# A change to a kernel

A Trainium2 kernel in Tile for eight cores. Each change is traced through the code before it is run; then its result is given, and at the end why.

## The inputs

From the reference program:

~~~python
kernel_name = 'mk_seq_preln_d1_jaxref_r4_85e362'
_drawn_inputs = setup_float32
def setup_float32(seed: int=0):
    np.random.seed(seed)
    _w = jnp.asarray
    def _L0_attn_setup():
        import jax, jax.numpy as jnp
        import numpy as np
        B, S, D, H = (2, 512, 256, 16)
        HD = D // H
        key = jax.random.key(0)
        ks = jax.random.split(key, 5)
        return {'x': jax.random.normal(ks[0], (B, S, D), dtype=jnp.float32), 'qkv_w': jax.random.normal(ks[1], (3 * D, D), dtype=jnp.float32) * (1.0 / np.sqrt(D)), 'qkv_b': jax.random.normal(ks[2], (3 * D,), dtype=jnp.float32) * 0.02, 'proj_w': jax.random.normal(ks[3], (D, D), dtype=jnp.float32) * (1.0 / np.sqrt(D)), 'proj_b': jax.random.normal(ks[4], (D,), dtype=jnp.float32) * 0.02}
    _L0_attn_in = _L0_attn_setup()
    def _L0_ffn_setup():
        import jax, jax.numpy as jnp
        import numpy as np
        FP8_MAX = 448.0
        key = jax.random.key(0)
        k_x, k_w, k_b = jax.random.split(key, 3)
        B, S, IN, OUT = (4, 2048, 256, 256)
        x = jax.random.normal(k_x, (B, S, IN), dtype=jnp.float32)
        w_fp32 = jax.random.normal(k_w, (OUT, IN), dtype=jnp.float32)
        weight_fp8 = w_fp32.astype(jnp.float8_e4m3fn).astype(jnp.float32)
        bias = jax.random.normal(k_b, (OUT,), dtype=jnp.float32)
        input_scale = jnp.ones((1,), dtype=jnp.float32)
        weight_scale = jnp.ones((1,), dtype=jnp.float32)
        return {'x': x, 'weight_fp8': weight_fp8, 'bias': bias, 'input_scale': input_scale, 'weight_scale': weight_scale}
    _L0_ffn_in = _L0_ffn_setup()
    _d = {'L0_attn_x': _L0_attn_in['x'], 'L0_attn_qkv_w': _L0_attn_in['qkv_w'], 'L0_attn_qkv_b': _L0_attn_in['qkv_b'], 'L0_attn_proj_w': _L0_attn_in['proj_w'], 'L0_attn_proj_b': _L0_attn_in['proj_b'], 'L0_ffn_weight_fp8': _L0_ffn_in['weight_fp8'], 'L0_ffn_bias': _L0_ffn_in['bias'], 'L0_ffn_input_scale': _L0_ffn_in['input_scale'], 'L0_ffn_weight_scale': _L0_ffn_in['weight_scale']}
    _x0 = _d['L0_attn_x']
    _d['L0_attn_x'] = jax.random.normal(jax.random.fold_in(jax.random.key(0), 1), (16, 512, 256), dtype=_x0.dtype)
    del _x0
    return _d
def setup_float32(seed=0):
    import zlib
    import numpy as np
    out = dict(_drawn_inputs(seed))
    spreads = {}
    factors = {}
    for name, (base, spread) in spreads.items():
        noise = np.random.default_rng([zlib.crc32(name.encode()), seed]).standard_normal(out[name].shape)
        drawn = base * np.exp(spread * noise) if base else spread * noise
        out[name] = jnp.asarray(drawn.astype(out[name].dtype))
    for name, factor in factors.items():
        out[name] = (out[name] * factor).astype(out[name].dtype)
    return out
def setup_inputs():
    return {k: jnp.asarray(v).astype(jnp.bfloat16) for k, v in setup_float32(0).items()}
~~~

## The kernel

This version passes the check below.

~~~python
from contextlib import ExitStack
import numpy as np
import concourse.bass as bass
from concourse import mybir
from concourse.masks import make_identity
F32 = mybir.dt.float32
I32 = mybir.dt.int32
BF16 = mybir.dt.bfloat16
ALU = mybir.AluOpType
ACTF = mybir.ActivationFunctionType
P = 128
S = 512
D = 256
H = 16
NB = 2
NT = S // P
GROUPS = [list(range(8))]
CHUNKS = [(0, 0, 2), (0, 2, 2), (1, 0, 2), (1, 2, 1), (1, 3, 1)]
def input_shard_spec():
    return {"L0_attn_x": (("core_a", "core_b", "hbm"), None, None)}
def kernel(tc, ins, outs):
    nc = tc.nc
    eng = mybir.EngineType
    with ExitStack() as es:
        const = es.enter_context(tc.sbuf_pool(name="const", bufs=1))
        every = [const.tile([P, 8, nq * D], BF16, name=f"every{c}") for c, (_, _, nq) in enumerate(CHUNKS)]
        cc = es.enter_context(
            tc.collective(replica_groups=GROUPS, shared_outs=[e[:] for e in every], sems=len(CHUNKS))
        )
        es.enter_context(tc.manual_schedule(engines={eng.PE, eng.Activation, eng.DVE, eng.Pool}))
        body(tc, nc, es, const, ins, outs[0], every, cc)
def body(tc, nc, es, const, ins, out, every, cc):
    work = es.enter_context(tc.sbuf_pool(name="work", bufs=2))
    small = es.enter_context(tc.sbuf_pool(name="small", bufs=4))
    ptp = es.enter_context(tc.sbuf_pool(name="ptp", bufs=6))
    psS = es.enter_context(tc.psum_pool(name="psS", bufs=3))
    psO = es.enter_context(tc.psum_pool(name="psO", bufs=1))
    psM = es.enter_context(tc.psum_pool(name="psM", bufs=1))
    x_d = ins["L0_attn_x"]
    bt = const.tile([P, P], BF16, name="bt")
    nc.vector.memset(bt[:], 0.0)
    x_sb = [const.tile([P, NT, D], BF16, name=f"x{b}") for b in range(NB)]
    wqkv = const.tile([P, 6, D], BF16, name="wqkv")
    wp = const.tile([P, 2, D], BF16, name="wp")
    wf = const.tile([P, 2, D], BF16, name="wf")
    w_d = ins["L0_attn_qkv_w"].rearrange("(c p) d -> p c d", p=P)
    xr = [x_d[b].rearrange("(p t) d -> p t d", p=P) for b in range(NB)]
    qb = ins["L0_attn_qkv_b"]
    nc.sync.dma_start(out=x_sb[0][:, 0:2, :], in_=xr[0][:, 0:2, :])
    nc.scalar.dma_start(out=wqkv[:, 0:4:2, :], in_=w_d[:, 0:4:2, :])
    nc.scalar.dma_start(out=wqkv[:, 1:4:2, :], in_=w_d[:, 1:4:2, :])
    nc.sync.dma_start(out=x_sb[0][:, 2:4, :], in_=xr[0][:, 2:4, :])
    nc.scalar.dma_start(out=wqkv[:, 4:6, :], in_=w_d[:, 4:6, :])
    for par in range(2):
        nc.sync.dma_start(
            out=bt[par:4:2, :].rearrange("G (i e) -> G i e", i=4)[:, :, 16 * par : 16 * par + 16],
            in_=qb[0:D].rearrange("(G i q e) -> q G i e", G=2, i=4, q=2)[par],
        )
    nc.sync.dma_start(out=bt[32:36, :], in_=qb[D : 3 * D].rearrange("(k p) -> k p", p=P))
    nc.sync.dma_start(out=wp[:], in_=ins["L0_attn_proj_w"].rearrange("(c p) d -> p c d", p=P))
    nc.sync.dma_start(out=wf[:], in_=ins["L0_ffn_weight_fp8"].rearrange("(c p) d -> p c d", p=P))
    pb_row = const.tile([1, 2, D], BF16, name="pb_row")
    nc.sync.dma_start(out=pb_row[:, 0, :], in_=ins["L0_attn_proj_b"].rearrange("(o d) -> o d", o=1))
    nc.sync.dma_start(out=pb_row[:, 1, :], in_=ins["L0_ffn_bias"].rearrange("(o d) -> o d", o=1))
    sc_in = const.tile([P, 2], BF16, name="sc_in")
    for i, n in enumerate(("L0_ffn_input_scale", "L0_ffn_weight_scale")):
        nc.sync.dma_start(out=sc_in[:, i : i + 1], in_=ins[n].rearrange("(o d) -> o d", o=1).to_broadcast([P, 1]))
    nc.sync.dma_start(out=x_sb[1][:], in_=xr[1])
    ident = const.tile([P, P], BF16, name="ident")
    make_identity(nc, ident[:])
    nhalf = const.tile([P, 8], F32, name="nhalf")
    nc.gpsimd.memset(nhalf[:], -0.5)
    zeros = const.tile([P, 272], BF16, name="zeros")
    nc.gpsimd.memset(zeros[:], 0.0)
    ones = const.tile([P, P], BF16, name="ones")
    nc.gpsimd.memset(ones[:], 1.0)
    wqT = const.tile([P, 2, 4, 4, 32], BF16, name="wqT")
    nc.vector.memset(wqT[:], 0.0)
    vaug = [const.tile([P, NT, H, 17], BF16, name=f"vaug{b}") for b in range(NB)]
    for b in range(NB):
        nc.vector.memset(vaug[b][:].rearrange("p t h i -> p (t h) i")[:, :, 16], 1.0)
    wkT = const.tile([P, 2, D], BF16, name="wkT")
    wvT = const.tile([P, 2, D], BF16, name="wvT")
    wpT = const.tile([P, 2, D], BF16, name="wpT")
    wfT = const.tile([P, 2, D], BF16, name="wfT")
    qT = [const.tile([P, 4, S], BF16, name=f"qT{b}") for b in range(NB)]
    kT = [const.tile([P, 2, S], BF16, name=f"kT{b}") for b in range(NB)]
    xn = [const.tile([P, NT, D], BF16, name=f"xn{b}") for b in range(NB)]
    xnT = [const.tile([P, 2, S], BF16, name=f"xnT{b}") for b in range(NB)]
    xb = [const.tile([P, NT, D], F32, name=f"xb{b}") for b in range(NB)]
    A = [const.tile([P, NT, D], BF16, name=f"A{b}") for b in range(NB)]
    R = const.tile([P, NB, 4, NT, 4], F32, name="R")
    bqk = const.tile([P, 36], F32, name="bqk")
    bv = const.tile([P, 2], BF16, name="bv")
    bias_bc = const.tile([P, 2, D], F32, name="bias_bc")
    cs = const.tile([P, 1], F32, name="cs")
    rin = const.tile([P, 1], F32, name="rin")
    def ps(pool, tag, shape, dt=F32):
        return pool.tile(shape, dt, name=tag, tag=tag)
    def norm_stats(srcs, mv):
        sts = [small.tile([P, 6], F32, name="st") for _ in srcs]
        for st, s in zip(sts, srcs):
            nc.vector.bn_stats(out=st[:], in_=s)
        for i, st in enumerate(sts):
            nc.vector.bn_aggr(out=mv[:, i, :], in_=st[:])
    def rstd(mv, rs, n):
        ve = small.tile([P, n], F32, name="ve")
        nc.vector.tensor_scalar_add(ve[:], mv[:, :, 1], 1e-5)
        nc.gpsimd.tensor_tensor(out=rs, in0=ve[:], in1=nhalf[:, :n], op=ALU.pow)
    mv0 = [const.tile([P, 2, 2], F32, name=f"mv0_{i}") for i in range(4)]
    rs0 = [const.tile([P, 2], F32, name=f"rs0_{i}") for i in range(4)]
    def ln_stats(b, hf):
        i = 2 * b + hf
        norm_stats([x_sb[b][:, 2 * hf + u, :] for u in range(2)], mv0[i])
        rstd(mv0[i], rs0[i][:], 2)
    def ln_norm(b, hf):
        i = 2 * b + hf
        for u in range(2):
            nc.vector.tensor_scalar(
                out=xn[b][:, 2 * hf + u, :], in0=x_sb[b][:, 2 * hf + u, :], scalar1=mv0[i][:, u, 0:1],
                scalar2=rs0[i][:, u : u + 1], op0=ALU.subtract, op1=ALU.mult,
            )
    def ln_norm_pool(b, hf):
        i = 2 * b + hf
        nm = const.tile([P, 2], F32, name=f"nm{i}")
        nc.gpsimd.tensor_tensor(out=nm[:], in0=mv0[i][:, :, 0], in1=rs0[i][:], op=ALU.mult)
        nc.gpsimd.tensor_scalar(out=nm[:], in0=nm[:], scalar1=-1.0, scalar2=0.0, op0=ALU.mult, op1=ALU.add)
        for u in range(2):
            nc.gpsimd.tensor_scalar(
                out=xn[b][:, 2 * hf + u, :], in0=x_sb[b][:, 2 * hf + u, :], scalar1=rs0[i][:, u : u + 1],
                scalar2=nm[:, u : u + 1], op0=ALU.mult, op1=ALU.add,
            )
    def ln_T(b, ts, pool, tag):
        pt = ps(pool, tag, [P, 2, len(ts) * P], BF16)
        for u, t in enumerate(ts):
            for k in range(2):
                nc.tensor.transpose(pt[:, k, u * P : (u + 1) * P], xn[b][:, t, k * P : (k + 1) * P], ident[:])
        nc.vector.tensor_copy(xnT[b][:, :, ts[0] * P : (ts[-1] + 1) * P], pt[:])
    def proj_mm(dst, b, w, c0, n):
        kind, g = w
        for k in range(2):
            lhsT = wqT[:, k, g].rearrange("p i e -> p (i e)") if kind == "q" else wkT[:, k, g * P : (g + 1) * P]
            nc.tensor.matmul(
                dst, lhsT=lhsT, rhs=xnT[b][:, k, c0 : c0 + n], start=(k == 0), stop=(k == 1), skip_group_check=True
            )
    def proj_dst(b, w, c0, n):
        kind, g = w
        return (qT if kind == "q" else kT)[b][:, g, c0 : c0 + n], (bqk[:, g : g + 1] if kind == "q" else bqk[:, 32 + g : 33 + g])
    def qk(b, items):
        pq = ps(psM, "m", [P, S])
        o = 0
        for w, c0, n in items:
            proj_mm(pq[:, o : o + n], b, w, c0, n)
            o += n
        o = 0
        for w, c0, n in items:
            dst, bias = proj_dst(b, w, c0, n)
            nc.vector.tensor_scalar_add(dst, pq[:, o : o + n], bias)
            o += n
    def vproj(b, hf, pool=psM, tag="m"):
        pv = ps(pool, tag, [P, 2, D])
        for u in range(2):
            for k in range(2):
                t = 2 * hf + u
                nc.tensor.matmul(
                    pv[:, u, :], lhsT=xnT[b][:, k, t * P : (t + 1) * P], rhs=wvT[:, k, :], start=(k == 0),
                    stop=(k == 1), skip_group_check=True,
                )
        nc.vector.tensor_copy(
            vaug[b][:, 2 * hf : 2 * hf + 2, :, 0:16], pv[:].rearrange("p t (h i) -> p t h i", i=16)
        )
    def w_T(pt, w, cs_):
        for k in range(2):
            for i, c in enumerate(cs_):
                nc.tensor.transpose(pt[:, k, i, :], w[:, c, k * P : (k + 1) * P], ident[:])
    def wpf_T():
        pt = ps(psM, "m", [P, 2, 2, 2, P], BF16)
        w_T(pt[:, 0], wp, (0, 1))
        w_T(pt[:, 1], wf, (0, 1))
        for i, wT in enumerate((wpT, wfT)):
            nc.vector.tensor_copy(wT[:].rearrange("p k e -> p (k e)"), pt[:, i].rearrange("p k c e -> p (k c e)"))
    rows = const.tile([1, 2, D], BF16, name="rows")
    rhi = const.tile([1, D], F32, name="rhi")
    def bias_rows():
        pv = ps(psM, "m", [1, D])
        for k in range(2):
            nc.tensor.matmul(pv[:], lhsT=bv[:, k : k + 1], rhs=wpT[:, k, :], start=(k == 0), stop=(k == 1))
        nc.vector.tensor_add(rhi[:], pv[:], pb_row[:, 0, :])
        nc.vector.tensor_copy(rows[:, 0, :], rhi[:])
        nc.vector.tensor_sub(rows[:, 1, :], rhi[:], rows[:, 0, :])
        sin32 = const.tile([P, 1], F32, name="sin32")
        nc.vector.tensor_copy(sin32[:], sc_in[:, 0:1])
        nc.vector.tensor_mul(cs[:], sc_in[:, 0:1], sc_in[:, 1:2])
        nc.vector.reciprocal(rin[:], sin32[:])
    def bias_all():
        pb = ps(psM, "m", [P, 2, D])
        for i, (lo, hi) in enumerate(((rows[:, 0, :], rows[:, 1, :]), (pb_row[:, 1, :], None))):
            nc.tensor.matmul(pb[:, i, :], lhsT=ones[0:1, :], rhs=lo, start=True, stop=hi is None, skip_group_check=True)
            if hi is not None:
                nc.tensor.matmul(pb[:, i, :], lhsT=ones[0:1, :], rhs=hi, start=False, stop=True, skip_group_check=True)
        nc.vector.tensor_copy(bias_bc[:], pb[:])
        for b in range(NB):
            nc.gpsimd.tensor_tensor(
                out=xb[b][:], in0=x_sb[b][:], in1=bias_bc[:, 0:1, :].to_broadcast([P, NT, D]), op=ALU.add
            )
    rounds = []
    for c, (b, q0, nq) in enumerate(CHUNKS):
        kn = 4 // nq
        for g in range(4):
            for k0 in range(0, NT, kn):
                rounds.append((c, b, q0, nq, g, list(range(k0, k0 + kn))))
    NR = len(rounds)
    s_tiles, p_tiles = {}, {}
    o_tile = [None]
    def scores(r):
        c, b, q0, nq, g, kts = rounds[r]
        ts = [ps(psS, "s", [P, 2, len(kts), nq * P]) for _ in range(2)]
        s_tiles[r] = ts
        for ki, kt in enumerate(kts):
            for j in range(4):
                nc.tensor.matmul(
                    ts[j // 2][:, j % 2, ki, :], lhsT=kT[b][32 * j : 32 * j + 32, g // 2, kt * P : (kt + 1) * P],
                    rhs=qT[b][32 * j : 32 * j + 32, g, q0 * P : (q0 + nq) * P], start=True, stop=True,
                    skip_group_check=True,
                )
    def exps(r):
        p_tiles[r] = []
        for t in s_tiles.pop(r):
            pT = ptp.tile(list(t.shape), BF16, name="pT", tag="pT")
            nc.scalar.activation(pT[:], t[:], ACTF.Exp, scale=0.25)
            p_tiles[r].append(pT)
    def pv(r):
        c, b, q0, nq, g, kts = rounds[r]
        if kts[0] == 0:
            o = ps(psO, "o", [P, nq, 4, 17])
            o_tile[0] = o
            nc.tensor.matmul(
                o[:].rearrange("p a b c -> p (a b c)"), lhsT=zeros[:, 0:P], rhs=zeros[:, 0 : nq * 68], start=True,
                stop=False, skip_group_check=True,
            )
        o = o_tile[0]
        pts = p_tiles.pop(r)
        for j in range(4):
            for ki, kt in enumerate(kts):
                for q in range(nq):
                    nc.tensor.matmul(
                        o[:, q, j, :], lhsT=pts[j // 2][:, j % 2, ki, q * P : (q + 1) * P],
                        rhs=vaug[b][:, kt, 8 * (g // 2) + 2 * j + g % 2, :], start=False, stop=(kt == NT - 1), skip_group_check=True,
                    )
        if kts[-1] == NT - 1:
            rr = R[:, b, g, q0 : q0 + nq, :]
            nc.vector.reciprocal(rr, o[:, :, :, 16])
            nc.vector.tensor_tensor(
                out=A[b][:, q0 : q0 + nq, P * (g // 2) : P * (g // 2) + P].rearrange("p t (j s i) -> p t j s i", s=2, i=16)[
                    :, :, :, g % 2, :
                ],
                in0=o[:, :, :, 0:16], in1=rr.unsqueeze(3).to_broadcast([P, nq, 4, 16]), op=ALU.mult,
            )
    def post(c):
        b, q0, nq = CHUNKS[c]
        n = nq * P
        aT = work.tile([P, 2, n], BF16, name=f"aT{nq}")
        x1 = work.tile([P, nq, D], F32, name=f"x1{nq}")
        x1b = work.tile([P, nq, D], F32, name=f"x1b{nq}")
        y = work.tile([P, nq, D], F32, name=f"y{nq}")
        cc_ = work.tile([P, nq, D], F32, name=f"c{nq}")
        xq = work.tile([P, nq, D], BF16, name=f"xq{nq}")
        xqT = work.tile([P, 2, n], BF16, name=f"xqT{nq}")
        res = const.tile([P, nq, D], BF16, name=f"res{c}")
        def transposes(src, t0):
            pt = ps(psM, "m", [P, 2, n], BF16)
            for u in range(nq):
                for k in range(2):
                    nc.tensor.transpose(pt[:, k, u * P : (u + 1) * P], src[:, t0 + u, k * P : (k + 1) * P], ident[:])
            return pt
        def linear(lT, wT):
            pp = ps(psM, "m", [P, nq, D])
            for u in range(nq):
                for k in range(2):
                    nc.tensor.matmul(
                        pp[:, u, :], lhsT=lT[:, k, u * P : (u + 1) * P], rhs=wT[:, k, :], start=(k == 0),
                        stop=(k == 1), skip_group_check=True,
                    )
            return pp
        def s1():
            pt = transposes(A[b], q0)
            nc.vector.tensor_copy(aT[:], pt[:])
        mv = small.tile([P, nq, 2], F32, name=f"mv{nq}")
        rs = small.tile([P, nq], F32, name=f"rs{nq}")
        rs2 = small.tile([P, nq], F32, name=f"rsb{nq}")
        def s2():
            pp = linear(aT, wpT)
            nc.vector.tensor_add(x1[:], pp[:], xb[b][:, q0 : q0 + nq, :])
            norm_stats([x1[:, u, :] for u in range(nq)], mv)
            rstd(mv, rs[:], nq)
            nc.gpsimd.tensor_tensor(
                out=x1b[:], in0=x1[:], in1=bias_bc[:, 1:2, :].to_broadcast([P, nq, D]), op=ALU.add
            )
        def s3():
            nc.vector.tensor_scalar_mul(rs2[:], rs[:], rin[:])
            for u in range(nq):
                nc.vector.tensor_scalar(
                    out=y[:, u, :], in0=x1[:, u, :], scalar1=mv[:, u, 0:1], scalar2=rs2[:, u : u + 1],
                    op0=ALU.subtract, op1=ALU.mult,
                )
            nc.vector.tensor_scalar(
                out=cc_[:].bitcast(I32), in0=y[:].bitcast(I32), scalar1=0x7F800000, scalar2=0x00400000,
                op0=ALU.bitwise_and, op1=ALU.bitwise_or,
            )
            nc.vector.tensor_scalar(
                out=cc_[:], in0=cc_[:], scalar1=1.5 * 2.0**-6, scalar2=2.0**20, op0=ALU.max, op1=ALU.mult
            )
        def s4():
            e = nc.vector if c == len(CHUNKS) - 1 else nc.gpsimd
            e.tensor_tensor(out=y[:], in0=y[:], in1=cc_[:], op=ALU.add)
            e.tensor_tensor(out=xq[:], in0=y[:], in1=cc_[:], op=ALU.subtract)
        def s5():
            pt = transposes(xq, 0)
            nc.vector.tensor_scalar(out=xqT[:], in0=pt[:], scalar1=448.0, scalar2=-448.0, op0=ALU.min, op1=ALU.max)
        def s6():
            pp = linear(xqT, wfT)
            nc.vector.scalar_tensor_tensor(
                out=res[:], in0=pp[:], scalar=cs[:], in1=x1b[:], op0=ALU.mult, op1=ALU.add
            )
            inc = cc.remote_dma_broadcast_einops(
                every[c][:], res[:].rearrange("p t d -> p (t d)"), remote_sem=cc.sems[c], repeat="R p f -> S p R f"
            )
            cc.wait_inc(cc.sems[c], inc, acquire=[every[c][:]])
            dst = out.rearrange("(r b) (p t) d -> b p r t d", b=NB, p=P)[b][:, :, q0 : q0 + nq, :]
            nc.sync.dma_start(out=dst.rearrange("p r t d -> p r (t d)"), in_=every[c][:])
        return [s1, s2, s3, s4, s5, s6]
    for G in range(2):
        pt = ps(psS, "s", [P, 2, 2, P], BF16)
        w_T(pt, wqkv, (G, 2 + G))
        for par in range(2):
            nc.scalar.copy(
                wqT[:, :, 2 * G + par, :, 16 * par : 16 * par + 16],
                pt[:, :, 0, :].rearrange("p k (i s e) -> p k i s e", i=4, s=2)[:, :, :, par, :],
            )
        nc.scalar.copy(wkT[:, :, G * P : (G + 1) * P], pt[:, :, 1, :])
    ln_stats(0, 0)
    ln_norm(0, 0)
    ln_stats(0, 1)
    ln_T(0, (0, 1), psM, "m")
    pbt = ps(psO, "o", [P, 36], BF16)
    nc.tensor.transpose(pbt[:], bt[0:36, :], ident[0:36, 0:36])
    nc.scalar.copy(bqk[:], pbt[:])
    nc.scalar.copy(bv[:], pbt[:, 34:36])
    pq = ps(psS, "s", [P, 2, S])
    proj_mm(pq[:, 0, 0:D], 0, ("q", 0), 0, D)
    proj_mm(pq[:, 1, 0:D], 0, ("k", 0), 0, D)
    dst, bias = proj_dst(0, ("k", 0), 0, D)
    nc.scalar.activation(dst, pq[:, 1, 0:D], ACTF.Identity, bias=bias)
    dst, bias = proj_dst(0, ("q", 0), 0, D)
    nc.vector.tensor_scalar_add(dst, pq[:, 0, 0:D], bias)
    ln_norm(0, 1)
    pt = ps(psS, "s", [P, 2, 2, P], BF16)
    w_T(pt, wqkv, (4, 5))
    nc.scalar.copy(wvT[:].rearrange("p k e -> p (k e)"), pt[:].rearrange("p k c e -> p (k c e)"))
    scores(0)
    ln_T(0, (2, 3), psM, "m")
    def f(fn, *args):
        return lambda: fn(*args)
    q, k = (lambda g: ("q", g)), (lambda g: ("k", g))
    fill = {r: [] for r in range(NR + 40)}
    def later(r, fn, *args):
        fill[r].append(lambda: fn(*args))
    pre = {0: [f(qk, 0, [(k(0), D, D), (q(1), 0, D)])]}
    later(0, vproj, 0, 0, psO, "o")
    later(1, qk, 0, [(k(1), 0, S)])
    later(2, vproj, 0, 1)
    later(2, qk, 0, [(q(2), 0, D), (q(3), 0, D)])
    later(4, qk, 0, [(q(0), D, D), (q(1), D, D)])
    later(5, qk, 0, [(q(2), D, D), (q(3), D, D)])
    later(6, wpf_T)
    later(7, bias_rows)
    later(8, bias_all)
    later(4, ln_stats, 1, 0)
    later(5, ln_norm_pool, 1, 0)
    later(6, ln_stats, 1, 1)
    later(7, ln_norm_pool, 1, 1)
    later(11, ln_T, 1, (0, 1, 2, 3), psM, "m")
    later(12, qk, 1, [(k(0), 0, S)])
    later(14, qk, 1, [(q(0), 0, D), (q(1), 0, D)])
    later(15, vproj, 1, 0)
    later(16, vproj, 1, 1)
    later(17, qk, 1, [(k(1), 0, S)])
    later(18, qk, 1, [(q(2), 0, D), (q(3), 0, D)])
    later(19, qk, 1, [(q(0), D, D), (q(1), D, D)])
    later(20, qk, 1, [(q(2), D, D), (q(3), D, D)])
    at = [(9, 10, 11, 12, 13, 14), (17, 18, 19, 20, 21, 22), (25, 26, 27, 28, 29, 30), (29, 30, 31, 32, 33, 34)]
    for c in range(len(CHUNKS) - 1):
        for r, fn in zip(at[c], post(c)):
            fill[r].insert(0, fn)
    for r in range(NR):
        exps(r)
        for fn in pre.get(r, []):
            fn()
        if r + 1 < NR:
            scores(r + 1)
        fs = fill.pop(r)
        for fn in fs[:1]:
            fn()
        if r > 0:
            pv(r - 1)
        for fn in fs[1:]:
            fn()
    pv(NR - 1)
    rest = [fn for r in sorted(fill) for fn in fill[r]]
    for fn in rest + post(len(CHUNKS) - 1):
        fn()
~~~

## The check

Each version is built for the chip and then run in the instruction-level simulator with its race detector on. The run must end, and the outputs must be finite and agree with the reference within bounds. A version can fail by a data race, a semaphore race, a deadlock, NaN or inf, wrong values, a read of memory that it has not written, or a refusal by the build. The simulator fills memory that was never written with NaN and refuses most reads of bytes that still belong to an earlier tile. Tile gives a tile its slot at its first write; tiles of one tag take their slots in the order in which the code first writes them, while other ready work may be reordered; a deadlock over slots is found when the kernel is built.

## Change 1, to the kernel above

~~~diff
--- before.py
+++ after.py
@@ -38,7 +38,7 @@
     psM = es.enter_context(tc.psum_pool(name="psM", bufs=1))
     x_d = ins["L0_attn_x"]
     bt = const.tile([P, P], BF16, name="bt")
-    nc.vector.memset(bt[:], 0.0)
+    nc.gpsimd.memset(bt[:], 0.0)
     x_sb = [const.tile([P, NT, D], BF16, name=f"x{b}") for b in range(NB)]
     wqkv = const.tile([P, 6, D], BF16, name="wqkv")
     wp = const.tile([P, 2, D], BF16, name="wp")
@@ -75,10 +75,11 @@
     ones = const.tile([P, P], BF16, name="ones")
     nc.gpsimd.memset(ones[:], 1.0)
     wqT = const.tile([P, 2, 4, 4, 32], BF16, name="wqT")
+    nc.gpsimd.memset(wqT[:, 0, 0, 0, 0:2], 0.0)
     nc.vector.memset(wqT[:], 0.0)
-    vaug = [const.tile([P, NT, H, 17], BF16, name=f"vaug{b}") for b in range(NB)]
+    vaug = [const.tile([P, NT, H, 32], BF16, name=f"vaug{b}") for b in range(NB)]
     for b in range(NB):
-        nc.vector.memset(vaug[b][:].rearrange("p t h i -> p (t h) i")[:, :, 16], 1.0)
+        nc.vector.memset(vaug[b][:, :, :, 16:32], 1.0)
     wkT = const.tile([P, 2, D], BF16, name="wkT")
     wvT = const.tile([P, 2, D], BF16, name="wvT")
     wpT = const.tile([P, 2, D], BF16, name="wpT")
@@ -104,9 +105,8 @@
         for i, st in enumerate(sts):
             nc.vector.bn_aggr(out=mv[:, i, :], in_=st[:])
     def rstd(mv, rs, n):
-        ve = small.tile([P, n], F32, name="ve")
-        nc.vector.tensor_scalar_add(ve[:], mv[:, :, 1], 1e-5)
-        nc.gpsimd.tensor_tensor(out=rs, in0=ve[:], in1=nhalf[:, :n], op=ALU.pow)
+        nc.gpsimd.tensor_scalar(out=rs, in0=mv[:, :, 1], scalar1=1.0, scalar2=1e-5, op0=ALU.mult, op1=ALU.add)
+        nc.gpsimd.tensor_tensor(out=rs, in0=rs, in1=nhalf[:, :n], op=ALU.pow)
     mv0 = [const.tile([P, 2, 2], F32, name=f"mv0_{i}") for i in range(4)]
     rs0 = [const.tile([P, 2], F32, name=f"rs0_{i}") for i in range(4)]
     def ln_stats(b, hf):
@@ -152,6 +152,13 @@
         for w, c0, n in items:
             proj_mm(pq[:, o : o + n], b, w, c0, n)
             o += n
+        (k0, g0), c0, n = items[0]
+        if len(items) == 2 and items[1][0] == (k0, g0 + 1) and k0 == "q":
+            nc.vector.tensor_tensor(
+                out=qT[b][:, g0 : g0 + 2, c0 : c0 + n], in0=pq[:].rearrange("p (g n) -> p g n", g=2),
+                in1=bqk[:, g0 : g0 + 2].unsqueeze(2).to_broadcast([P, 2, n]), op=ALU.add,
+            )
+            return
         o = 0
         for w, c0, n in items:
             dst, bias = proj_dst(b, w, c0, n)
@@ -232,10 +239,10 @@
     def pv(r):
         c, b, q0, nq, g, kts = rounds[r]
         if kts[0] == 0:
-            o = ps(psO, "o", [P, nq, 4, 17])
+            o = ps(psO, "o", [P, nq, 4, 32])
             o_tile[0] = o
             nc.tensor.matmul(
-                o[:].rearrange("p a b c -> p (a b c)"), lhsT=zeros[:, 0:P], rhs=zeros[:, 0 : nq * 68], start=True,
+                o[:].rearrange("p a b c -> p (a b c)"), lhsT=zeros[:, 0:P], rhs=zeros[:, 0 : nq * P], start=True,
                 stop=False, skip_group_check=True,
             )
         o = o_tile[0]
@@ -291,13 +298,14 @@
         def s2():
             pp = linear(aT, wpT)
             nc.vector.tensor_add(x1[:], pp[:], xb[b][:, q0 : q0 + nq, :])
+        def s2b():
             norm_stats([x1[:, u, :] for u in range(nq)], mv)
             rstd(mv, rs[:], nq)
+            nc.gpsimd.tensor_tensor(out=rs2[:], in0=rs[:], in1=rin[:].to_broadcast([P, nq]), op=ALU.mult)
             nc.gpsimd.tensor_tensor(
                 out=x1b[:], in0=x1[:], in1=bias_bc[:, 1:2, :].to_broadcast([P, nq, D]), op=ALU.add
             )
         def s3():
-            nc.vector.tensor_scalar_mul(rs2[:], rs[:], rin[:])
             for u in range(nq):
                 nc.vector.tensor_scalar(
                     out=y[:, u, :], in0=x1[:, u, :], scalar1=mv[:, u, 0:1], scalar2=rs2[:, u : u + 1],
@@ -328,7 +336,7 @@
             cc.wait_inc(cc.sems[c], inc, acquire=[every[c][:]])
             dst = out.rearrange("(r b) (p t) d -> b p r t d", b=NB, p=P)[b][:, :, q0 : q0 + nq, :]
             nc.sync.dma_start(out=dst.rearrange("p r t d -> p r (t d)"), in_=every[c][:])
-        return [s1, s2, s3, s4, s5, s6]
+        return [s1, s2, s2b, s3, s4, s5, s6]
     for G in range(2):
         pt = ps(psS, "s", [P, 2, 2, P], BF16)
         w_T(pt, wqkv, (G, 2 + G))
@@ -339,73 +347,74 @@
             )
         nc.scalar.copy(wkT[:, :, G * P : (G + 1) * P], pt[:, :, 1, :])
     ln_stats(0, 0)
+    ln_stats(0, 1)
     ln_norm(0, 0)
-    ln_stats(0, 1)
-    ln_T(0, (0, 1), psM, "m")
+    pt = ps(psS, "s", [P, 2, 2, P], BF16)
+    w_T(pt, wqkv, (4, 5))
+    nc.scalar.copy(wvT[:].rearrange("p k e -> p (k e)"), pt[:].rearrange("p k c e -> p (k c e)"))
     pbt = ps(psO, "o", [P, 36], BF16)
     nc.tensor.transpose(pbt[:], bt[0:36, :], ident[0:36, 0:36])
     nc.scalar.copy(bqk[:], pbt[:])
     nc.scalar.copy(bv[:], pbt[:, 34:36])
-    pq = ps(psS, "s", [P, 2, S])
-    proj_mm(pq[:, 0, 0:D], 0, ("q", 0), 0, D)
-    proj_mm(pq[:, 1, 0:D], 0, ("k", 0), 0, D)
+    ln_T(0, (0, 1), psM, "m")
+    pk = ps(psS, "s", [P, S])
+    pq = ps(psS, "s", [P, S])
+    proj_mm(pk[:, 0:D], 0, ("k", 0), 0, D)
+    proj_mm(pq[:, 0:D], 0, ("q", 0), 0, D)
     dst, bias = proj_dst(0, ("k", 0), 0, D)
-    nc.scalar.activation(dst, pq[:, 1, 0:D], ACTF.Identity, bias=bias)
+    nc.scalar.activation(dst, pk[:, 0:D], ACTF.Identity, bias=bias)
     dst, bias = proj_dst(0, ("q", 0), 0, D)
-    nc.vector.tensor_scalar_add(dst, pq[:, 0, 0:D], bias)
+    nc.vector.tensor_scalar_add(dst, pq[:, 0:D], bias)
     ln_norm(0, 1)
-    pt = ps(psS, "s", [P, 2, 2, P], BF16)
-    w_T(pt, wqkv, (4, 5))
-    nc.scalar.copy(wvT[:].rearrange("p k e -> p (k e)"), pt[:].rearrange("p k c e -> p (k c e)"))
+    ln_T(0, (2, 3), psM, "m")
     scores(0)
-    ln_T(0, (2, 3), psM, "m")
     def f(fn, *args):
         return lambda: fn(*args)
     q, k = (lambda g: ("q", g)), (lambda g: ("k", g))
     fill = {r: [] for r in range(NR + 40)}
-    def later(r, fn, *args):
-        fill[r].append(lambda: fn(*args))
+    tail = {r: [] for r in range(NR + 40)}
     pre = {0: [f(qk, 0, [(k(0), D, D), (q(1), 0, D)])]}
-    later(0, vproj, 0, 0, psO, "o")
-    later(1, qk, 0, [(k(1), 0, S)])
-    later(2, vproj, 0, 1)
-    later(2, qk, 0, [(q(2), 0, D), (q(3), 0, D)])
-    later(4, qk, 0, [(q(0), D, D), (q(1), D, D)])
-    later(5, qk, 0, [(q(2), D, D), (q(3), D, D)])
-    later(6, wpf_T)
-    later(7, bias_rows)
-    later(8, bias_all)
-    later(4, ln_stats, 1, 0)
-    later(5, ln_norm_pool, 1, 0)
-    later(6, ln_stats, 1, 1)
-    later(7, ln_norm_pool, 1, 1)
-    later(11, ln_T, 1, (0, 1, 2, 3), psM, "m")
-    later(12, qk, 1, [(k(0), 0, S)])
-    later(14, qk, 1, [(q(0), 0, D), (q(1), 0, D)])
-    later(15, vproj, 1, 0)
-    later(16, vproj, 1, 1)
-    later(17, qk, 1, [(k(1), 0, S)])
-    later(18, qk, 1, [(q(2), 0, D), (q(3), 0, D)])
-    later(19, qk, 1, [(q(0), D, D), (q(1), D, D)])
-    later(20, qk, 1, [(q(2), D, D), (q(3), D, D)])
-    at = [(9, 10, 11, 12, 13, 14), (17, 18, 19, 20, 21, 22), (25, 26, 27, 28, 29, 30), (29, 30, 31, 32, 33, 34)]
+    fill[0] += [f(vproj, 0, 0, psO, "o")]
+    fill[1] += [f(qk, 0, [(k(1), 0, S)])]
+    fill[2] += [f(vproj, 0, 1)]
+    tail[2] += [f(qk, 0, [(q(2), 0, D), (q(3), 0, D)])]
+    fill[4] += [f(qk, 0, [(q(0), D, D), (q(1), D, D)])]
+    fill[5] += [f(qk, 0, [(q(2), D, D), (q(3), D, D)])]
+    fill[6] += [wpf_T]
+    fill[7] += [bias_rows]
+    fill[8] += [bias_all]
+    tail[3] += [f(ln_stats, 1, 0)]
+    tail[4] += [f(ln_norm_pool, 1, 0)]
+    tail[5] += [f(ln_stats, 1, 1)]
+    tail[6] += [f(ln_norm_pool, 1, 1)]
+    fill[11] += [f(ln_T, 1, (0, 1, 2, 3), psM, "m")]
+    fill[12] += [f(qk, 1, [(k(0), 0, S)])]
+    tail[14] += [f(qk, 1, [(q(0), 0, D), (q(1), 0, D)])]
+    fill[15] += [f(vproj, 1, 0)]
+    fill[16] += [f(vproj, 1, 1)]
+    tail[17] += [f(qk, 1, [(k(1), 0, S)])]
+    tail[18] += [f(qk, 1, [(q(2), 0, D), (q(3), 0, D)])]
+    fill[19] += [f(qk, 1, [(q(0), D, D), (q(1), D, D)])]
+    fill[20] += [f(qk, 1, [(q(2), D, D), (q(3), D, D)])]
+    at = [(9, 10, 10, 11, 12, 13, 14), (17, 18, 18, 19, 20, 21, 22), (25, 26, 26, 27, 28, 29, 30), (29, 30, 30, 30, 31, 32, 32)]
     for c in range(len(CHUNKS) - 1):
-        for r, fn in zip(at[c], post(c)):
-            fill[r].insert(0, fn)
+        for i, (r, fn) in enumerate(zip(at[c], post(c))):
+            (fill if i in (0, 1, 5, 6) else tail)[r].insert(0, fn)
     for r in range(NR):
         exps(r)
         for fn in pre.get(r, []):
             fn()
         if r + 1 < NR:
             scores(r + 1)
-        fs = fill.pop(r)
-        for fn in fs[:1]:
+        for fn in fill[r]:
             fn()
         if r > 0:
             pv(r - 1)
-        for fn in fs[1:]:
+        for fn in tail[r]:
             fn()
     pv(NR - 1)
-    rest = [fn for r in sorted(fill) for fn in fill[r]]
-    for fn in rest + post(len(CHUNKS) - 1):
+    for r in range(NR, NR + 8):
+        for fn in fill[r] + tail[r]:
+            fn()
+    for fn in post(len(CHUNKS) - 1):
         fn()
~~~

### Trace

1. The hunks in order.
 - `bt` memset moves from `nc.vector` to `nc.gpsimd`.
 - Pool clears 2 columns of `wqT` before the DVE clear.
 - `vaug{b}` goes from 17 to 32 columns per head, with 16:32 set to 1.0.
 - `rstd` drops tile `ve`; both instructions are now on Pool, the second in place on `rs`.
 - `qk` gains a merged path for a pair of q groups.
 - `o` (tag "o") becomes [P, nq, 4, 32], and the zeroing matmul is nq*128 wide.
 - `s2` splits into `s2` and `s2b`; `rs2` is made on Pool.
 - The prologue is reordered: `wvT` is built earlier, `pk` and `pq` are two tiles of tag "s", and `ln_T(0,(2,3))` precedes `scores(0)`.
 - The scheduler now has `fill` and `tail` lists, a new `at`, and a final loop over rounds NR to NR+7.

2. `bt` and `wqT`. The DMAs write `bt[par:4:2]` and `bt[32:36]` over the memset. This write-after-write pair is on one tile, and Tile orders it whatever the engine. The same holds for `nc.gpsimd.memset(wqT[:, 0, 0, 0, 0:2], 0.0)` before the DVE memset. Rows 4..31 of `bt` are still zeroed before the transpose of `bt[0:36, :]`. Pool writes SBUF here, which is legal.

3. `vaug`. Each tile is 4*16*32*2 = 4096 B per partition, up from 2176, so the two add under 4 KiB. `vproj` writes 0:16 and the memset writes 16:32, so all 32 columns of the `rhs` are written. For nq=2, `o` holds 2*4*32 = 256 fp32 = 1 KiB, inside one 2 KiB bank. `zeros[:, 0 : nq * P]` takes 256 of 272 columns. The opening matmul with `start=True` covers all of them, and the Trainium skill's PSUM page says a later matmul without the first flag adds where the bit is set. `o[:, :, :, 16]` is still the sum of weights. Closed.

4. `rstd`. Pool computes mv*1.0+1e-5 into `rs`, then pow with -0.5, all in SBUF. The second instruction reads the same partitions that its own core wrote, so the cross-core hazard on the GPSIMD page does not arise. `rs` is an AP at both calls. In `s2b`, `rin[:].to_broadcast([P, nq])` reads `rin`, written by `bias_rows` in `fill[7]`.

5. `qk` merge. For `[(q(2),0,D),(q(3),0,D)]`: k0="q", g0=2, and items[1][0] equals ("q",3). `pq` [P,512] splits into g=2 by n=256, the out is `qT[b][:, 2:4, 0:256]`, and the bias is [P,2,256]. There is one PSUM input, as the skill's limit for VectorE allows. The pair (k(0), q(1)) fails the test because ("k",1) is not ("q",1), so it takes the old loop. A one-item call stops at `len(items) == 2`.

6. Prologue. In order, the "s" tiles are two weight transposes, the `wvT` transpose, `pk`, `pq`, then the two of `scores(0)`, with bufs=3. Each earlier tile's reader is placed before the write that needs its slot: `pk` reuses the first slot, freed by the scalar copies of G=0, and `scores(0)` reuses those of `wvT` and `pk`. Does `ln_T(0,(2,3))` before `scores(0)` read anything unwritten? `ln_norm(0, 1)` stands before it, so no. `pk` and `pq` of [P, 512] fp32 take one bank each.

7. Rounds: chunk 0 has 0-7, chunk 1 8-15, chunk 2 16-23, chunk 3 24-27, chunk 4 28-31, so NR=32. First trips: at r=0 `pre` writes k(0) D.. and q(1) before `scores(1)`, and `vproj(0,0)` uses tag "o" before `pv(0)` opens its own tile. At r=2 `fill[2]` writes `vaug` tiles 2 and 3 before `pv(1)`. `scores(4)` at r=3 needs k(1) from `fill[1]` and q(2) from `tail[2]`; both are earlier. Middle trips: `scores(16)` at r=15 needs `fill[12]` and `tail[14]`; `scores(20)` at r=19 needs `tail[17]` and `tail[18]`; `scores(24)` at r=23 needs `fill[19]`. All hold.

8. Post steps, chunk 0: `at[0] = (9, 10, 10, 11, 12, 13, 14)`. i=0,1,5,6 go to `fill`, the rest to `tail`: s1 in fill[9], s2 in fill[10], s2b in tail[10], s3 in tail[11], s4 in tail[12], s5 in fill[13], s6 in fill[14]. The two entries at 10 fall in different lists, and `fill` runs first. `pv(7)` ran at r=8, so `A` is ready for s1. Chunks 1 and 2 have the same shape at 17.. and 25..; no list receives two steps of one chunk.

9. Chunk 3: `(29, 30, 30, 30, 31, 32, 32)`. Steps go in by `(fill if i in (0, 1, 5, 6) else tail)[r].insert(0, fn)`. i=2 gives `tail[30] = [s2b]`; i=3 inserts s3 at index 0, giving `tail[30] = [s3, s2b]`. Does another entry or a reversal restore the order? Chunk 2 puts s3 and s4 in tail[27] and tail[28], nothing in tail[30], and the run loop is `for fn in tail[r]: fn()`, which is forward. So s3 is issued before s2b.

10. What s3 of chunk 3 reads at r=30: `scalar1=mv[:, u, 0:1], scalar2=rs2[:, u : u + 1]`. For nq=1 the tags are `mv1` and `rsb1`; chunk 3 is the first chunk with nq=1. `mv` is written only by `norm_stats` and `rs2` only by the Pool multiply, both in s2b. Neither tile has had a write, so neither has a slot or defined bytes. Tile derives dependencies from the traced order, so a later write cannot feed this read; it would be ordered after it. `x1` is written by s2 in fill[30], so only the statistics are missing.

11. The same fault again: i=5 and i=6 both land in `fill[32]`, giving `[s6, s5]`. s6 runs `linear(xqT, wfT)` with `xqT1` never written. This comes later than step 10.

12. Remaining: the last chunk runs `post(4)` in list order, and the loop to NR+7 covers r=32. No further fault there.

13. Weighing: steps 2 to 8 close. Steps 9 to 11 do not: the inverted pair is fixed in the traced program, so it is certain on every schedule. It is met first as s3's read of `mv` and `rs2`, tiles without any earlier write. The printed lines do not show whether tracing or the simulator reports it, but the nature is a read of never-written memory. NaN or a build message is the lesser alternative.

Verdict before the run: it reads memory that it has not written, or goes out of bounds (chance of passing: 3 in 100).

### Result

The version read memory that it had not written, or went out of bounds.

~~~text
concourse.bass_interp.WorkerFailure: Worker process crashed during simulation: 2 (exit code 1), 3 (exit code 1), 4 (exit code 1), 6 (exit code 1), 7 (exit code 1), 8 (exit code 1)
Worker 2 raised RuntimeError: Attempt to read data for sbuf tensor mv1_316 (id: 103) accessed memory that's uninitialized
(The other workers' errors are in this exception's `raised`, and on stderr.)
~~~

## Trying a fix

Step 9 found it, step 10 its read: the tensor `mv1_316` (id 103) is the `mv` of tag `mv1`, read by chunk 3's `s3` at r=30. Step 11 names its twin in `fill[32]`. Visiting the steps in reverse under `insert(0, fn)` mends both and keeps `at`.

~~~diff
--- before.py
+++ after.py
@@ -399,5 +399,5 @@
     at = [(9, 10, 10, 11, 12, 13, 14), (17, 18, 18, 19, 20, 21, 22), (25, 26, 26, 27, 28, 29, 30), (29, 30, 30, 30, 31, 32, 32)]
     for c in range(len(CHUNKS) - 1):
-        for i, (r, fn) in enumerate(zip(at[c], post(c))):
+        for i, (r, fn) in reversed(list(enumerate(zip(at[c], post(c))))):
             (fill if i in (0, 1, 5, 6) else tail)[r].insert(0, fn)
     for r in range(NR):
~~~

Front insertion in reverse gives `tail[30] = [s2b, s3]` and `fill[32] = [s5, s6]`, so `mv`, `rs2` and `xqT` are written before they are read. Rounds, lists, tile sizes and slot counts stay as they were. Chunks 0 to 2 keep their order. The remaining risk is a fault past round 30 that the crash hid, such as in the last sends; chunk 3 and `post(4)` share tags with two slots each, which suffices. Chance of passing: 92 in 100.

The patched version passed the check.

The run confirms that the patched version passes the check with `s2b` before `s3` and `s5` before `s6`; it was not run on a chip. The patch cures the fault and gives up no part of the change. The other place to mend, `fill[32]`, is covered by the same line. The forecast's "two slots each" is false for `mv1`, `rs1` and `rsb1`: their pool `small` has `bufs=4`; only the `work` tiles have two.

## Why change 1 failed

The deciding rule comes from the code: repeated `insert(0, fn)` in forward order reverses steps that share a list, and the round loop runs each list forward. Before the change, each of chunks 0 to 3 had six different rounds, so no two of its steps shared a list.

A chip would be harmed too (not run): by the code, `s3` would normalize with whatever bytes lay there, and the rows of chunk 3 would come out wrong, likely without an error.

The trace in hindsight. Steps 9 and 10 decided it, and both hold. Recounting gives 32 rounds (8+8+8+4+4) and 4096 against 2176 B for each `vaug` tile. The result settles step 13's doubt: the program was built, and the simulator reported the read as uninitialized, not as NaN. The failing run stopped before step 11's fault showed, so that one rests on the code. No deciding step rested on left-out lines. Which of `mv` and `rs2` would be named was left open in the trace; the message named the first.

To carry over. When a change puts two steps of one ordered sequence into the same list, work out the resulting order by hand, since `insert(0, ...)` in forward order reverses them; then check each step's reads against the writers that remain ahead of it.
